# A change to a kernel

A Trainium2 kernel in raw Bass. Each change is traced through the code before it is run; then its result is given, and at the end why.

## The inputs

The reference program's inputs, by name, type and shape:

~~~text
x: float32 [4, 64, 256, 256]
L0_conv_kw1: float32 [1, 1, 8, 8, 2]
L0_conv_kw2: float32 [1, 1, 8, 8, 2]
L0_conv_qw1: float32 [1, 1, 8, 8, 2]
L0_conv_qw2: float32 [1, 1, 8, 8, 2]
L0_conv_vw1: float32 [1, 1, 8, 8, 2]
L0_conv_vw2: float32 [1, 1, 8, 8, 2]
L0_conv_mix_w1: float32 [1, 1, 32, 32, 2]
L0_conv_mix_w2: float32 [1, 1, 32, 32, 2]
L0_conv_mix_bias: float32 [1]
L0_conv_mix_skip_w: float32 [1, 1]
L0_conv_mix_skip_b: float32 [1]
L0_conv_mix_norm_w: float32 [1]
L0_conv_mix_norm_b: float32 [1]
L0_conv_norm1_w: float32 [1]
L0_conv_norm1_b: float32 [1]
L0_conv_an_w: float32 [1]
L0_conv_an_b: float32 [1]
L0_conv_norm2_w: float32 [1]
L0_conv_norm2_b: float32 [1]
L0_conv_mon_w: float32 [1]
L0_conv_mon_b: float32 [1]
~~~

## The kernel

This version passes the check below. Parts that the changes do not touch are left out, as marked.

~~~python
import numpy as np
from contextlib import ExitStack
import concourse.bass as bass
from concourse import mybir
B, IMGS, H, W = 4, 64, 256, 256
GROUPS, GW = 32, 8
HC = WC = 2
NU, NV = 64, 32
LU, LV = 17, 8
LOW = LU * LV
U0 = 8
PAIRS, QUADS, NG = IMGS // 2, IMGS // 4, IMGS // 8
TABLES = 17
LAG = 3
RING = 4
# ... lines 16 to 23 stand in the diff
SCALARS = 9
SC_N1W, SC_N1B, SC_AW, SC_N2W, SC_K, SC_MW, SC_OW, SC_AB, SC_OB = range(SCALARS)
U_ORDER = np.concatenate([np.arange(-8, 9), np.arange(9, 32), np.arange(-32, -8)])
def place(image):
    return 4 * (image // 4) + 2 * (image % 2) + image // 2 % 2
def tables():
    p = np.arange(128)
    u = U_ORDER
    ang = lambda a, b: 2 * np.pi * ((np.outer(a, b)) % 256) / 256
    fwd = np.zeros((128, HC, 2, NU))
    for a in range(HC):
        h = 2 * p + a
        fwd[:, a, 0], fwd[:, a, 1] = np.cos(ang(h, u)), np.sin(ang(h, u))
    gw = np.zeros((128, WC, 2, 2, NV))
    for c in range(WC):
        w = c * 128 + p
        co, si = np.cos(ang(w, np.arange(NV))), np.sin(ang(w, np.arange(NV)))
        gw[:, c, 0, 0], gw[:, c, 0, 1] = co, -si
        gw[:, c, 1, 0], gw[:, c, 1, 1] = -si, -co
# ... lines 43 to 45 left out
    v, w = np.arange(NV), np.arange(W)
    both = np.where(v == 0, 1, 2)[:, None]
    inv_w = np.tile(np.concatenate([both * np.cos(ang(v, w)), -both * np.sin(ang(v, w))]), (2, 1))
    stand = np.arange(IMGS)
    group_of = (p[:, None] // GW == np.arange(16)[None, :])
    side = (stand[:, None] // 2 % 2 == p[None, :] // 64)
    pair = (2 * (stand[:, None] // 4) + stand[:, None] % 2 == np.arange(PAIRS)[None, :])
    rows = np.stack([p % 64 != NV, p % 64 == 0, -1.0 * (p % 64 == NV), p % 64 != U0, p < 64, p >= 64]
# ... lines 54 to 56 left out
    turn = np.zeros((2, 2, NV, 2, 2, NV))
    for v in range(NV):
# ... lines 59 to 62 left out
    return {"t_fwd": f(fwd), "t_w": f(gw), "t_inv_h": f(inv_h), "t_inv_w": f(inv_w),
            "t_group": f(group_of), "t_eye": f(np.eye(IMGS)), "t_side": f(side), "t_pair": f(pair),
            "t_mirror": f(mirror), "t_turn": f(turn), "t_rows": f(rows), "t_sel": f(p[:, None] % GROUPS == np.arange(GROUPS)[None, :])}
def spectral_block(nc, x, mix_re, mix_im, mix_mirror, low_w, low_mix, scalars,
# ... lines 67 to 73 left out
    with ctx:
# ... lines 75 to 79 left out
        Y = sb("Y", [128, WC, 2, IMGS, NU])
        SQ = sb("SQ", [128, RING, HC * W])
        T = sb("T", [128, 4, W])
        QP = sb("QP", [128, QRING, GROUPS])
        FWD = sb("FWD", [128, HC, 128])
        GWT = sb("GWT", [128, WC, 2, 2, NV])
        GWR = sb("GWR", [128, WC, 2, 2, NV])
        TURN = sb("TURN", [128, 128])
        INVH = sb("INVH", [128, 2, H])
        INVW = sb("INVW", [128, W])
# ... lines 90 to 95 left out
        SEL = sb("SEL", [128, GROUPS])
# ... lines 97 to 102 left out
        MIX = sb("MIX", [128, 2, NV])
        OMEGA = sb("OMEGA", [128, NV])
# ... lines 105 to 108 left out
        ALPHA = sb("ALPHA", [128, 2, 8, GROUPS])
        STA = sb("STA", [IMGS, 64])
        MR = sb("MR", [128, 6, GROUPS])
# ... lines 112 to 115 left out
        S = Y[:, 0, 0, :, :].rearrange("p (q t j) n -> p q t j n", t=2, j=2)
# ... lines 117 to 130 left out
        late = Y[0:IMGS, 1, 1, :, :].rearrange("p i u -> p (i u)")
        A, MA, D = (low3(late[:, 64 * i:64 * i + 2 * LOW], 2) for i in (16, 24, 32))
        EI = late[:, 64 * 32 + 2 * LOW:64 * 32 + 2 * LOW + IMGS]
# ... lines 134 to 140 left out
        MRE, MIM, MMIR = af[:, 0:NV], af[:, NV:2 * NV], af[:, 2 * NV:2 * NV + 2]
# ... lines 142 to 147 left out
        psY = [bank(f"psY{i}") for i in range(2)]
# ... lines 149 to 151 left out
        psM = [psY[0], psY[1], psP[2]]
# ... lines 153 to 167 left out
        y_kept = sem("y_kept")
# ... lines 169 to 199 left out
        powers = sem("powers")
        powers_weighted = sem("powers_weighted")
        energy_part = sem("energy_part")
        mode_weighted = sem("mode_weighted")
# ... lines 204 to 211 left out
        c2_kept = sem("c2_kept")
# ... lines 213 to 215 left out
        d_added = sem("d_added")
# ... lines 217 to 219 left out
        vector_alpha = sem("vector_alpha")
        x_scaled = sem("x_scaled")
        t_made = sem("t_made")
        t_kept = sem("t_kept")
        synth_made = sem("synth_made")
        out_made = sem("out_made")
        def by_vector(b, i):
            return b == B - 1 and i % 4 == 3 and i >= 16
        def scaled_by_pool(b, n):
            return 64 * b + n - (max(n // 4 - 4, 0) if b == B - 1 else 0)
        def second(b):
            return LAG if b < B - 1 else 1
        def out_bank(b, n):
            return (psP + [psB])[n % 4]
        def second_bank(b):
            return psY[1] if b < B - 1 else psY[0]
        def coef_bank(b, part):
            return second_bank(b) if part else psT[1]
        def low_bank(b, part):
# ... lines 239 to 245 stand in the diff
            return AHEADf[n // 4][:, n % 4, :] if nb and n < AHEAD else Xf[:, n, :]
        def image_in(nb, n):
            return (ahead_in[n // 4], 16 * nb) if nb and n < AHEAD else (loaded(n), 16 * nb + 16)
        def loaded(n):
            return load_first[n // 2] if n % 2 == 0 and n // 2 in HALVED else load_done[n // 2]
        def over(ap, dims):
            return bass.AP(ap.tensor, ap.offset, [list(ap.ap[0])] + dims)
        x_v = x.rearrange("b c (p a) w -> b p c (a w)", a=HC)
        out_v = out.rearrange("b c (p a) w -> b p c (a w)", a=HC)
        block = ctx.enter_context(nc.Block())
        @block.sync
        def _(sp):
            def load_images(nb, n0, n1, done):
                sp.dma_start(Xf[:, n0:n1, :], x_v[nb, :, n0:n1, :]).then_inc(done, 16)
            def store_images(b, n0, n1, done):
                sp.wait_ge(out_made, 64 * b + n1)
                sp.dma_start(out_v[b, :, n0:n1, :], Xf[:, n0:n1, :]).then_inc(done, 16)
            def load(nb, q):
                if q in HALVED:
# ... lines 265 to 284 left out
            small = [(GWT[:, :, :, :, :].rearrange("p a b n v -> p (a b n v)"), t_w), (flat(INVH[:, :, :]), t_inv_h),
                     (INVW[:, :], t_inv_w), (GROUP[:, :], t_group), (EYE[:, :], t_eye), (SEL[:, :], t_sel),
# ... lines 287 to 294 left out
            def batch(b, more):
                if more:
                    sp.wait_ge(products, 8 * b + 5)
                    sp.dma_start(AHEADf[0], x_v[b + 1, :, 0:4, :]).then_inc(ahead_in[0], 16)
                    sp.wait_ge(energy_part, 10 * b + 8)
                    sp.dma_start(AHEADf[1], x_v[b + 1, :, 4:8, :]).then_inc(ahead_in[1], 16)
                for q in range(PAIRS):
                    store(b, q)
                    if more and q > AHEAD // 2:
                        reload(b + 1, q - 1)
                if more:
# ... lines 306 to 308 left out
            for b in range(B):
                batch(b, b < B - 1)
            for q in range(PAIRS):
                sp.wait_ge(store_done[q], 16 * B)
            for q in HALVED:
                sp.wait_ge(store_first[q], 16 * B)
        @block.tensor
        def _(pe):
            mm = nc.tensor.matmul
            def forward(nb, p):
                if not (isinstance(nb, int) and nb == 0 and p < 2):
                    pe.wait_ge(y_kept, 32 * nb + p - 1)
                for i in range(2):
                    pe.wait_ge(*image_in(nb, 2 * p + i))
                    for c in range(WC):
                        for a in range(HC):
                            last = mm(psY[p % 2][:, (2 * i + c) * 128:(2 * i + c + 1) * 128],
# ... lines 326 to 328 left out
            def add_squares(nb, k):
                if nb:
                    pe.wait_ge(t_kept, 32 * (nb - 1) + min(2 * (k + LAG + 1) + 2, 32))
# ... lines 332 to 334 left out
            def raw_modes(b, m, steps):
                for step in steps:
                    c, k = step // 2, step % 2
                    for t in range(2):
                        last = mm(psR[m % 2][64 * t:64 * t + 64, :], GWR[:, c, k, :, :].rearrange("p r v -> p (r v)"),
                                  Y[:, c, k, 16 * m + 8 * t:16 * m + 8 * t + 8, :],
                                  start=step == 0, stop=step == 3)
                    if step == 3:
                        last.then_inc(raw_made, 1)
            def turn_modes(b, m):
# ... lines 345 to 347 left out
                for pair in range(4):
                    for t in range(2):
                        rows = slice(64 * t, 64 * t + 64)
                        last = mm(over(psM[(2 * m + t) % 3][:, 64 * pair:64 * pair + 1], [[256, 2], [1, 64]]),
# ... lines 352 to 354 left out
            def inverse_h(b, q):
                for n, (q0, q1) in enumerate(PIECES):
                    if q == q0:
                        pe.wait_ge(s_ready, 3 * b + n + 1)
                if q:
                    pe.wait_ge(t_kept, 32 * b + 2 * q)
                for part in range(2):
                    for h in range(2):
                        rows = slice(64 * h, 64 * (h + 1))
                        last = mm(psT[h][:, 0:H],
                                  S[rows, q, part, :, :].rearrange("p j n -> p (j n)"),
                                  INVH[rows, part, :], start=part == 0, stop=part == 1)
                last.then_inc(t_made, 1)
            def inverse_w(b, s):
                pe.wait_ge(t_kept, 32 * b + s + 1)
                if s == 1:
                    pe.wait_ge(d_added, 6 * b + 4)
                if s > 1:
                    pe.wait_ge(out_made, 64 * b + 2 * s - 2)
                for a in range(HC):
                    for i in range(2):
                        rows = slice(64 * i, 64 * (i + 1))
                        last = mm(out_bank(b, 2 * s + i)[:, W * a:W * (a + 1)], T[rows, s % 4, 128 * a:128 * (a + 1)],
                                  INVW[rows, :], start=True, stop=True)
# ... lines 379 to 385 stand in the diff
                pe.wait_ge(coef_made, 2 * b + part + 1)
                mm(coef_bank(b, part)[:, 320:416], SIDE[:, :], RC, start=True, stop=True)
                mm(coef_bank(b, part)[:, 416:480], ONES[0:IMGS, :], E2, start=True, stop=True).then_inc(coef_spread, 1)
            def turn_low(b, part):
                j0, j1 = (0, 4 * SPLIT) if part == 0 else (4 * SPLIT, 32)
                pe.wait_ge(d_made, 2 * b + part + 1)
                for r in range(2):
                    for v in range(LV):
                        vals = D[:, r, :].rearrange("p (u v) -> p u v", v=LV)[:, :, v]
                        col = LV * r + v
                        for h in range(2):
                            last = mm(low_bank(b, part)[64 * h:64 * h + LU, col:16 * (j1 - j0):16], vals, EI[:, 2 * j0 + h:2 * j1:2],
                                      start=True, stop=True)
                last.then_inc(d_turned, 1)
            def warm(n):
                for _ in range(n):
                    mm(psZ[0][:, 0:256], ONES[:, :], FWD[:, :, :].rearrange("p a n -> p (a n)"), start=True, stop=True)
            def attend(b):
                warm(WARM[0])
                pe.wait_ge(totals_in, b + 1)
                mm(psTot[:, 0:64], ONES[:, :], TOT, start=True, stop=True).then_inc(totals_made, 1)
                for c in range(WC):
                    mm(psSta[0:IMGS, 16 * c:16 * (c + 1)], Y[:, c, 0, :, U0], GROUP[:, :], start=True, stop=True)
                pe.wait_ge(pad_made, b + 1)
                mm(psSta[0:IMGS, 32:64], PAD, SEL[:, :], start=True, stop=True).then_inc(sums_made, 1)
                warm(WARM[1])
                pe.wait_ge(scaled_w, 4 * b + 2)
# ... lines 413 to 422 left out
                raw_modes(b, 0, (0,))
# ... lines 424 to 428 left out
                raw_modes(b, 0, (1, 2, 3))
                raw_modes(b, 1, (0,))
                pe.wait_ge(qk_ready, b + 1)
                for n in range(8):
                    o, size = (72, 64) if n // 4 else (0, 72)
                    src = QKV[:, (n % 4) // 2, n % 2, o:o + size]
                    last = nc.tensor.transpose(psQ[0:size, 64 * n:64 * (n + 1)], src, EYE[:, :])
                last.then_inc(qk_turned, 1)
                turn_modes(b, 0)
                pe.wait_ge(qk_kept, 2 * b + 2)
                for n in range(4):
                    size, q, k = ((72, n, 2 + n), (64, 2 + n, 4 + n))[n // 2]
                    last = mm(psB[0:IMGS, 256:320], QT[0:size, q, :], QT[0:size, k, :], start=n == 0, stop=n == 3)
                last.then_inc(logits_made, 1)
                raw_modes(b, 1, (1,))
                pe.wait_ge(probs_made, b + 1)
                nc.tensor.transpose(psB[0:IMGS, 320:384], PR[:, 0, :], EYE[:, :]).then_inc(probs_turned, 1)
                pe.wait_ge(probs_kept, b + 1)
                mm(psA[0:IMGS, 0:2 * LOW], PR[:, 1, :], QKV[:, 2, :, :].rearrange("p r n -> p (r n)"),
                   start=True, stop=True).then_inc(att_made, 1)
                raw_modes(b, 1, (2, 3))
                raw_modes(b, 2, (0,))
# ... lines 451 to 463 stand in the diff
                    if new:
                        if u == LAG:
                            pe.wait_ge(mode_weighted, 8 * b + 8)
# ... lines 467 to 475 stand in the diff
                        add_squares(b + 1, u - LAG - 1)
                    if u < QUADS:
# ... lines 478 to 492 stand in the diff
            for n in range(6):
                mm(psZ[0][:, 0:128], ONES[:, :], ONES[:, :], start=True, stop=True)
            pe.wait_ge(fwd_in, 16)
            for k in range(QUADS):
                forward(0, 2 * k)
                forward(0, 2 * k + 1)
                if k:
                    add_squares(0, k - 1)
            pe.wait_ge(tables_in, 16 * TABLES)
            add_squares(0, QUADS - 1)
            pe.wait_ge(setup_done, 1)
            for b in range(B):
                attend(b)
                produce(b, b < B - 1)
        @block.scalar
        def _(act):
            def keep_y(nb, p):
                act.wait_ge(y_made, 32 * nb + p + 1)
                i0 = place(2 * p)
                nc.scalar.activation(Y[:, :, :, i0:i0 + 3:2, :].rearrange("p c k i u -> p i (c k) u"),
                                     psY[p % 2][:, :].rearrange("p (i n u) -> p i n u", i=2, u=NU), ACT.Copy)\
                    .then_inc(y_kept, 1)
# ... lines 515 to 519 left out
            def keep_raw(b, m):
                act.wait_ge(raw_made, 4 * b + m + 1)
                nc.scalar.activation(raw_of(m), psR[m % 2][:, :], ACT.Copy).then_inc(raw_kept, 1)
            def mode_powers(b, g):
                act.wait_ge(modes_made, 8 * b + g + 1)
                nc.scalar.activation(pow_of(g), psM[g % 3][:, 0:256].rearrange("p (j n) -> p j n", j=4),
                                     ACT.Square).then_inc(powers, 1)
            def turn(q0, q1, v1):
                nc.scalar.activation(S[:, q0:q1, 1, :, 0:v1], S[:, q0:q1, 0, :, NV:NV + v1], ACT.Copy)
                return nc.scalar.activation(S[:, q0:q1, 1, :, NV:NV + v1], S[:, q0:q1, 0, :, 0:v1], ACT.Copy, scale=-1.0)
            def turn_group(b, g):
                act.wait_ge(products, 8 * b + g + 1)
                turn(2 * g, 2 * g + 2, NV).then_inc(turned, 1)
            def keep_t(b, p):
                if p in (0, 4 * SPLIT):
                    act.wait_ge(scl_kept, 4 * b + (2 if p == 0 else 4))
                act.wait_ge(t_made, 16 * b + p // 2 + 1)
                if p >= 4:
                    act.wait_ge(synth_made, 64 * b + 2 * p - 6)
                nc.scalar.activation(T[:, p % 4, :], psT[p % 2][:, 0:H], ACT.Identity,
                                     bias=BIA[:, p:p + 1], scale=SCL[:, p:p + 1]).then_inc(t_kept, 1)
            def vector_alphas(b, part):
                if part == 0:
                    act.wait_ge(mode_weighted, 8 * b + 8)
# ... lines 544 to 550 stand in the diff
            def add_one(b, g):
                act.wait_ge(alpha_made, 8 * b + g + 1)
                al = ALPHA[:, g % 2, :, :].rearrange("p i g -> p (i g)")
                nc.scalar.activation(al, al, ACT.Identity, bias=ONES[:, 0:1], scale=1.0).then_inc(one_added, 1)
            def root(b, part):
                act.wait_ge(var_made, 2 * b + part + 1)
                nc.scalar.activation(IM[:, 29:30], IM[:, 28:29], ACT.Sqrt).then_inc(root_made, 1)
            def low_piece(b, n):
                act.wait_ge(d_added, 6 * b + 2 * n + 2)
                turn(*PIECES[n], LV).then_inc(s_ready, 1)
            def attend(b):
                act.wait_ge(gvar_made, b + 1)
                nc.scalar.activation(MR[:, 4, :], MR[:, 3, :], ACT.Sqrt).then_inc(groot_made, 1)
                act.wait_ge(z_raw, 2 * b + 1)
                nc.scalar.activation(ZT.rearrange("p (n i) -> p n i", n=8),
                                     psZ[0][:, :].rearrange("p (i n) -> p n i", n=8), ACT.Copy).then_inc(z_kept, 1)
                act.wait_ge(z_raw, 2 * b + 2)
                nc.scalar.activation(ZT0, psZ[1][0:64, 0:IMGS], ACT.Copy).then_inc(z_kept, 1)
                act.wait_ge(ivar_made, 3 * b + 1)
                nc.scalar.activation(IM[:, 5:6], IM[:, 4:5], ACT.Sqrt).then_inc(iroot_made, 1)
                nc.scalar.activation(IM[:, 21:22], IM[:, 20:21], ACT.Exp)
                keep_raw(b, 0)
                act.wait_ge(qk_turned, b + 1)
                for n in range(2):
                    size = (72, 64)[n]
# ... lines 576 to 621 stand in the diff
                    if 0 < u < QUADS:
# ... lines 623 to 645 stand in the diff
                square(0, 2 * p + 1)
                keep_y(0, p)
            for b in range(B):
                attend(b)
                produce(b, b < B - 1)
        @block.gpsimd
        def _(pool):
            P = nc.gpsimd
            n_table = [0]
            def setup(ins):
                ins.then_inc(setup_pool, 1)
                n_table[0] += 1
                pool.wait_ge(setup_pool, n_table[0])
            def table(out, a, s1, s2, op0, op1=None):
                return P.tensor_scalar(out, a, s1, s2, op0) if op1 is None else \
                    P.tensor_scalar(out, a, s1, s2, op0, op1)
            def scalar_tables():
                k, mw = SC[:, SC_K:SC_K + 1], SC[:, SC_MW:SC_MW + 1]
                setup(P.tensor_tensor(KK[:, 0:1], mw, SC[:, SC_OW:SC_OW + 1], MUL))
# ... lines 665 to 671 left out
            def mixer_tables():
# ... lines 673 to 683 left out
                setup(P.tensor_copy(w3[:, 1:NV], MRE[:, 1:NV]))
# ... lines 685 to 721 left out
            def weigh(b, g):
                pool.wait_ge(powers, 8 * b + g + 1)
                v = pow_of(g).rearrange("p j (r v) -> p j r v", r=2)
                P.tensor_tensor(v, v, over(OMEGA[:, 0:1], [[0, 4], [0, 2], [1, NV]]), MUL).then_inc(powers_weighted, 1)
            def add_products(b, g):
                pool.wait_ge(mode_weighted, 8 * b + g + 1)
                w = weighted_of(g)
                P.tensor_tensor(S[:, 2 * g:2 * g + 2, 0, :, :].rearrange("p q j n -> p q (j n)"),
                                w[:, 0, :].rearrange("p (q n) -> p q n", q=2),
                                w[:, 1, :].rearrange("p (q n) -> p q n", q=2), ADD).then_inc(products, 1)
            def mix_low(b):
                d2 = TMP[:, 1, :, :]
                low_w = lambda r: over(LM[:, r, 0:1], [[0, 2], [1, LOW]])
                pool.wait_ge(att_kept, b + 1)
                pool.wait_ge(raw_made, 4 * b + 2)
                P.tensor_tensor(MA, ATT, low_w(0), MUL).then_inc(low_mixed, 1)
                P.tensor_tensor(d2, ATT[:, ::-1, :], low_w(1), MUL).then_inc(low_mixed, 1)
                P.tensor_copy(A, ATT).then_inc(low_mixed, 1)
                pool.wait_ge(low_mixed, 5 * b + 3)
                for r, op in enumerate((SUB, ADD)):
                    P.tensor_tensor(MA[:, r, :], MA[:, r, :], d2[:, r, :], op).then_inc(low_mixed, 1)
            def alphas(b, g):
                if g in (0, SPLIT):
                    pool.wait_ge(c2_kept, 2 * b + 1 + (g > 0))
                P.tensor_tensor(ALPHA[:, g % 2, :, :], over(MR[:, 5, 0:1], [[0, 8], [1, GROUPS]]),
                                over(C2[:, 8 * g:8 * g + 1], [[1, 8], [0, GROUPS]]), MUL).then_inc(alpha_made, 1)
            def scale_x(b, i):
                if b and i < AHEAD:
                    pool.wait_ge(loaded(i), 16 * b + 16)
                v = X[:, i, :, :].rearrange("p a (g j) -> p a g j", j=GW)
# ... lines 752 to 771 stand in the diff
                        if i == 8 * g and g < NG - 1:
                            if b or g:
                                pool.wait_ge(x_scaled, scaled_by_pool(b, 8 * g))
                            alphas(b, g + 1)
                        if i == 4 * LAG + 12 and b < B - 1:
                            pool.wait_ge(coef_made, 2 * b + 2)
                        if i in behind:
                            weigh(b, behind[i])
                            add_products(b, behind[i])
                        if not by_vector(b, i):
                            scale_x(b, i)
            pool.wait_ge(setup_vec, 3)
            pool.wait_ge(tables_in, 16 * TABLES)
            scalar_tables()
            mixer_tables()
            low_tables()
            for b in range(B):
                batch(b)
        @block.vector
        def _(dve):
# ... lines 792 to 824 left out
            def sum_squares(nb, p):
# ... lines 826 to 828 left out
                for n in (2 * p, 2 * p + 1):
                    dve.wait_ge(squared, 64 * nb + n + 1)
                    V.tensor_reduce(QP[:, 4 * (k % 2) + place(n) % 4, :],
                                    SQ[:, n % RING, :].rearrange("p (a g j) -> p g a j", a=HC, j=GW),
                                    AX.XY, ADD).then_inc(q_summed, 1)
            def weigh_modes(b, g):
                dve.wait_ge(powers, 8 * b + g + 1)
                tt(weighted_of(g).rearrange("p t (n v) -> p t n v", v=NV),
                   psM[g % 3][:, :].rearrange("p (t n v) -> p t n v", t=2, v=NV),
                   over(MIX[:, 0, 0:1], [[NV, 2], [0, 8], [1, NV]]), MUL).then_inc(mode_weighted, 1)
            def fold_powers(b, g):
                dve.wait_ge(powers_weighted, 8 * b + g + 1)
                V.tensor_reduce(FP[:, 4 * g:4 * g + 4], pow_of(g), AX.X, ADD).then_inc(energy_part, 1)
            def attend(b):
                dve.wait_ge(y_kept, 32 * b + 32)
# ... lines 844 to 849 left out
                tt(PAD.rearrange("p (k i) -> p k i", i=4), over(psS[:, 0:1], [[1, 16], [0, 4]]),
                   over(ROWS[:, 6:7], [[0, 16], [1, 4]]), MUL).then_inc(pad_made, 1)
                dve.wait_ge(totals_made, b + 1)
                n_g = 1.0 / (IMGS * H * GW)
                m, q, v, ve, rt, r = (MR[:, n, :] for n in (0, 1, 2, 3, 4, 5))
                step(ts(MR[:, 0:2, :].rearrange("p n g -> p (n g)"), psTot[:, 0:64], n_g, None, MUL))
# ... lines 856 to 860 left out
                step(tt(OWN.rearrange("p (n c g) -> p n c g", n=2, c=WC),
                        over(MR[:, 0, 0:1], [[5 * GROUPS, 2], [16, WC], [1, 16]]),
                        over(GROUP[:, 0:1], [[0, 2], [0, WC], [1, 16]]), MUL))
# ... lines 864 to 876 left out
                mr, rr = MR[0:IMGS, 0, 0:32], MR[0:IMGS, 5, 0:32]
                step(ts(t[0], mr, float(H * GW), None, MUL))
# ... lines 879 to 905 left out
                def weights(n0, n1):
                    n, dst, t = n1 - n0, QKV[:, n0:n1, :, :], TMP[:, 0:n1 - n0, :, :]
                    do(tt(dst, over(LW[:, n0, 0, 0:1], [[2 * LOW, n], [0, 2], [1, LOW]]),
                          over(AT[:, 1, 0:1], [[0, n], [LOW, 2], [1, LOW]]), MUL))
                    do(tt(t, over(LW[:, n0, 1, 0:1], [[2 * LOW, n], [0, 2], [1, LOW]]),
                          over(AT[:, 0, 0:1], [[0, n], [LOW, 2], [1, LOW]]), MUL))
                    wait_link()
                    return tt(dst, dst, t, ADD)
                weights(0, 2).then_inc(qk_ready, 1)
                dve.wait_ge(qk_ready, b + 1)
                do(weights(2, 3))
                dve.wait_ge(logits_made, b + 1)
                step(V.tensor_reduce(im(7), psB[0:IMGS, 256:320], AX.X, ALU.max))
                ts(im(8), im(7), -LOGIT_SCALE, None, MUL).then_inc(max_made, 1)
                do(ts(XL2, XL.rearrange("p r n -> p (r n)"), 2.0, None, MUL))
                dve.wait_ge(exp_made, b + 1)
                step(V.reciprocal(im(10), im(9)))
                ts(PR[:, 0, :], PR[:, 0, :], im(10), None, MUL).then_inc(probs_made, 1)
                do(tt(XO, XL, over(OLOW[:, 0:1], [[0, 2], [1, LOW]]), MUL))
                dve.wait_ge(probs_turned, b + 1)
# ... lines 926 to 933 stand in the diff
                dve.wait_ge(att_kept, b + 1)
                wait_link()
                do(dot(DUMP, ATT, low3(XL2, 2), 2.0, im(15)))
                dve.wait_ge(iroot_made, 3 * b + 2)
                step(V.reciprocal(im(13), im(5)))
                step(ts(im(13), im(13), sc(SC_AW), None, MUL))
                step(stt(im(14), im(11), im(13), im(15), MUL, ADD))
                step(stt(im(14), im(14), im(13), im(2), MUL, ADD))
                ts(im(4), im(14), 0.0, EPS, ALU.max, ADD).then_inc(ivar_made, 1)
                do(ts(im(17), im(14), 0.0, kk(1), ALU.max, MUL))
                do(dot(DUMP, ATT, XO, 2.0, im(27)))
                do(dot(QKV[:, 1, :, :], QKV[:, 0, :, :], over(OLOW[:, 0:1], [[0, 2], [1, LOW]]), 1.0, im(30)))
                wait_link()
                step(stt(im(30), im(30), im(13), im(27), MUL, ADD))
                step(stt(im(30), im(30), im(13), im(26), MUL, ADD))
                do(ts(im(30), im(30), im(17), None, ADD))
                dve.wait_ge(iroot_made, 3 * b + 3)
                step(V.reciprocal(im(16), im(22)))
                do(ts(im(23), im(16), kk(2), None, MUL))
# ... lines 953 to 962 stand in the diff
                weigh_modes(b, 3)
                deviations(b, 0)
                do(ts(EI, EYE[:, :], im(13), None, MUL))
                coefficients(b, 0)
# ... lines 967 to 980 stand in the diff
                dve.wait_ge(energy_sum, 2 * b + part + 1)
                step(ts(im(28), coef_bank(b, part)[0:IMGS, 496:497], im(30), 0.0, ADD, ALU.max))
                ts(im(28), im(28), im(24), EPS * EPS, MUL, ADD).then_inc(var_made, 1)
            def coefficients(b, part):
                dve.wait_ge(root_made, 2 * b + part + 1)
                step(V.reciprocal(im(31), im(29)))
                do(ts(im(32), im(31), im(23), 1.0, MUL, ADD))
                do(ts(im(33), im(31), im(25), kk(5), MUL, ADD))
                do(ts(RC[:, 0:32], PAIR[:, :], im(31), im(16), MUL, MUL))
                wait_link()
                do(ts(im(34), im(32), im(29), im(22), MUL, MUL))
                do(ts(RC[:, 32:64], PAIR[:, :], im(33), None, MUL))
                do(ts(RC[:, 64:96], PAIR[:, :], im(32), None, MUL))
                step(ts(E2, EYE[:, :], im(32), None, MUL))
                V.memset(im(35), 0.0).then_inc(coef_made, 1)
            def low_outputs(b, part):
                if part == 0:
                    dve.wait_ge(low_mixed, 5 * b + 5)
                stt(D, A, im(34), MA, MUL, ADD).then_inc(d_made, 1)
            def keep_spread(b, part):
                p0, p1 = ((0, 4 * SPLIT), (4 * SPLIT, PAIRS))[part]
                ps = coef_bank(b, part)
                dve.wait_ge(coef_spread, 2 * b + part + 1)
                do(ts(BIA[:, p0:p1], ps[:, 352 + p0:352 + p1], ROWS[:, 1:2], None, MUL))
                ts(SCL[:, p0:p1], ps[:, 320 + p0:320 + p1], ROWS[:, 0:1], None, MUL).then_inc(scl_kept, 1)
                wait_link()
                stt(BIA[:, p0:p1], ps[:, 384 + p0:384 + p1], ROWS[:, 2:3], BIA[:, p0:p1], MUL, ADD).then_inc(scl_kept, 1)
                V.tensor_copy(C2[:, 2 * p0:2 * p1], ps[:, 416 + 2 * p0:416 + 2 * p1]).then_inc(c2_kept, 1)
            def add_low(b, n):
                q0, q1 = PIECES[n]
                base = 0 if n < 2 else q0
                dve.wait_ge(d_turned, 2 * b + 1 + (n > 1))
                dve.wait_ge(turned, 8 * b + q1 // 2)
                for h in range(2):
                    rows = slice(64 * h, 64 * h + LU)
                    s = S[rows, q0:q1, 0, :, :].rearrange("p q j (r v) -> p q (j r) v", r=2)[:, :, :, 0:LV]
                    d = low_bank(b, n > 1)[rows, 32 * (q0 - base):32 * (q1 - base)].rearrange("p (q n v) -> p q n v", n=4, v=LV)
                    tt(s, s, d, ADD).then_inc(d_added, 1)
# ... lines 1019 to 1025 stand in the diff
                    dve.wait_ge(x_scaled, scaled_by_pool(b, n) + 1)
                dve.wait_ge(synth_made, 64 * b + n + 1)
                tt(v, v, out_bank(b, n)[:, :], ADD).then_inc(out_made, 1)
# ... lines 1029 to 1037 stand in the diff
                        if u != QUADS - 1:
                            sum_squares(b + 1, 2 * (u - LAG) + 1)
# ... lines 1040 to 1058 stand in the diff
            dve.wait_ge(tables_in, 16 * TABLES)
            dve.wait_ge(setup_done, 1)
            for b in range(B):
                attend(b)
                produce(b, b < B - 1)
def kernel(x, L0_conv_kw1, L0_conv_kw2, L0_conv_qw1, L0_conv_qw2, L0_conv_vw1, L0_conv_vw2, L0_conv_mix_w1,
           L0_conv_mix_w2, L0_conv_mix_bias, L0_conv_mix_skip_w, L0_conv_mix_skip_b, L0_conv_mix_norm_w,
           L0_conv_mix_norm_b, L0_conv_norm1_w, L0_conv_norm1_b, L0_conv_an_w, L0_conv_an_b, L0_conv_norm2_w,
           L0_conv_norm2_b, L0_conv_mon_w, L0_conv_mon_b):
    import concourse.bacc as bacc
    from concourse.bass_utils import run_bass_kernel_spmd
    def low(w1, w2):
        w1, w2 = np.asarray(w1)[0, 0], np.asarray(w2)[0, 0]
        rows = np.concatenate([w2, w1, np.zeros((1,) + w1.shape[1:], w1.dtype)])
        return rows.transpose(2, 0, 1).reshape(-1)
    low_w = np.concatenate([low(L0_conv_qw1, L0_conv_qw2), low(L0_conv_kw1, L0_conv_kw2),
                            low(L0_conv_vw1, L0_conv_vw2)])
    w1, w2 = np.asarray(L0_conv_mix_w1)[0, 0], np.asarray(L0_conv_mix_w2)[0, 0]
    by_u = {u: (w1[u] if u >= 0 else w2[u + 32]) for u in range(-32, 32)}
# ... lines 1078 to 1095 left out
    out = nc.dram_tensor("out", (B, IMGS, H, W), mybir.dt.float32, kind="ExternalOutput").ap()
# ... lines 1097 to 1099 left out
~~~

## The check

Each version is built for the chip and then run in the instruction-level simulator with its race detector on. The run must end, and the outputs must be finite and agree with the reference within bounds. A version can fail by a data race, a semaphore race, a deadlock, NaN or inf, wrong values, a read of memory that it has not written, or a refusal by the build. The simulator fills memory that was never written with NaN and refuses most reads of bytes that still belong to an earlier tile.

## Change 1, to the kernel above

~~~diff
--- before.py
+++ after.py
@@ -16,8 +16,8 @@
 QRING = 8
 AHEAD = 8
 HALVED = (0, PAIRS - 2, PAIRS - 1)
-SPLIT = 5
-WARM = (2, 4)
+SPLIT = 4
+WARM = (2, 3)
 PIECES = ((0, 2), (2, 2 * SPLIT), (2 * SPLIT, QUADS))
 EPS = 1e-5
 LOGIT_SCALE = float(64 * 64) * 64.0
@@ -239,7 +239,7 @@
             return second_bank(b) if part else psB
         def factors(n):
             q = n // 4 - 4
-            return psY[1][:, GROUPS * q:GROUPS * q + 1] if q < 6 else psY[0][:, GROUPS * (q - 6):GROUPS * (q - 6) + 1]
+            return psY[1][:, GROUPS * q:GROUPS * q + 1] if q < 4 else psY[0][:, GROUPS * (q - 4):GROUPS * (q - 4) + 1]
         def image(nb, n):
             return AHEADx[n // 4][:, n % 4, :, :] if nb and n < AHEAD else X[:, n, :, :]
         def flat_image(nb, n):
@@ -379,7 +379,7 @@
                         if a == HC - 1:
                             last.then_inc(synth_made, 1)
             def energy(b, part):
-                pe.wait_ge(energy_part, 10 * b + (6, 10)[part])
+                pe.wait_ge(energy_part, 10 * b + (5, 10)[part])
                 mm(coef_bank(b, part)[0:IMGS, 496:497], FPH, ONES[:, 0:1],
                    start=True, stop=True).then_inc(energy_sum, 1)
             def spread(b, part):
@@ -451,13 +451,14 @@
                 turn_modes(b, 1)
                 raw_modes(b, 2, (1, 2, 3))
                 raw_modes(b, 3, (0,))
+                energy(b, 0)
                 turn_modes(b, 2)
-                raw_modes(b, 3, (1, 2, 3))
-                energy(b, 0)
+                raw_modes(b, 3, (1, 2))
                 spread(b, 0)
                 turn_low(b, 0)
+                raw_modes(b, 3, (3,))
+                inverse_h(b, 0)
                 turn_modes(b, 3)
-                inverse_h(b, 0)
             def produce(b, more):
                 for u in range(QUADS + (LAG if more else 0)):
                     new = more and u >= LAG
@@ -467,9 +468,9 @@
                         forward(b + 1, 2 * (u - LAG))
                         if u == LAG + 1:
                             pe.wait_ge(var_made, 2 * b + 2)
-                        if u == LAG + 4:
+                        if u == LAG + 2:
                             pe.wait_ge(c2_kept, 2 * b + 2)
-                        if u == LAG + 5:
+                        if u == LAG + 3:
                             pe.wait_ge(d_added, 6 * b + 6)
                         forward(b + 1, 2 * (u - LAG) + 1)
                     if new and u > LAG:
@@ -478,15 +479,17 @@
                         inverse_w(b, 2 * u)
                         if u + 1 < QUADS:
                             inverse_h(b, u + 1)
-                        if new and u in (LAG, LAG + 3, LAG + 4):
+                        if new and u in (LAG, LAG + 2):
                             pe.wait_ge(y_kept, 32 * (b + 1) + 2 * (u - LAG) + 2)
                         if u == second(b):
                             energy(b, 1)
-                        if u == second(b) + 3:
-                            spread(b, 1)
-                        if u == second(b) + 4:
+                        if u == second(b) + 2:
                             turn_low(b, 1)
                         inverse_w(b, 2 * u + 1)
+                        if u == second(b) + 1:
+                            if new:
+                                pe.wait_ge(y_kept, 32 * (b + 1) + 2 * (u - LAG) + 2)
+                            spread(b, 1)
                 if more:
                     add_squares(b + 1, QUADS - 1)
             pe.wait_ge(setup_vec, 1)
@@ -544,7 +547,7 @@
                 else:
                     act.wait_ge(d_added, 6 * b + 6)
                     act.wait_ge(powers, 8 * b + 8)
-                for i in ((19, 23, 27, 31, 35, 39), (43, 47, 51, 55, 59, 63))[part]:
+                for i in ((19, 23, 27, 31), (35, 39, 43, 47, 51, 55, 59, 63))[part]:
                     last = nc.scalar.activation(over(factors(i), [[1, GROUPS]]), MR[:, 5, :], ACT.Identity,
                                                 bias=ONES[:, 0:1], scale=C2[:, place(i):place(i) + 1])
                 last.then_inc(vector_alpha, 1)
@@ -576,46 +579,46 @@
                     nc.scalar.activation(QT[0:size, 4 * n:4 * n + 4, :].rearrange("p n i -> p (n i)"),
                                          psQ[0:size, 256 * n:256 * (n + 1)], ACT.Copy).then_inc(qk_kept, 1)
                 mode_powers(b, 0)
+                mode_powers(b, 1)
                 act.wait_ge(max_made, b + 1)
                 nc.scalar.activation(PR[:, 0, :], psB[0:IMGS, 256:320], ACT.Exp, bias=IM[:, 8:9],
                                      scale=LOGIT_SCALE, accum_out=IM[:, 9:10]).then_inc(exp_made, 1)
                 nc.scalar.activation(IM[:, 21:22], IM[:, 20:21], ACT.Sqrt)
-                for k in range(2):
-                    p = 64 * k + NV
-                    nc.scalar.activation(INVW[p:p + 1, :].rearrange("p (g j) -> p g j", j=GW),
-                                         over(MR[p:p + 1, 1, 0:32], [[1, 32], [0, GW]]), ACT.Copy)
                 act.wait_ge(att_made, b + 1)
                 nc.scalar.activation(QKV[:, 0, :, :].rearrange("p r n -> p (r n)"), psA[0:IMGS, 0:2 * LOW], ACT.Square,
                                      accum_out=IM[:, 18:19])
                 nc.scalar.activation(QKV[:, 1, 0, 0:2 * LU], psA[0:IMGS, 0:2 * LOW:LV], ACT.Square,
                                      accum_out=IM[:, 19:20]).then_inc(att_squared, 1)
                 nc.scalar.activation(ATT.rearrange("p r n -> p (r n)"), psA[0:IMGS, 0:2 * LOW], ACT.Copy).then_inc(att_kept, 1)
-                mode_powers(b, 1)
                 def norm_root(m):
                     act.wait_ge(ivar_made, 3 * b + 2 + m)
                     nc.scalar.activation(IM[:, 5 + 17 * m:6 + 17 * m], IM[:, 4:5], ACT.Sqrt).then_inc(iroot_made, 1)
                 norm_root(0)
-                turn_group(b, 0)
                 keep_raw(b, 1)
                 norm_root(1)
+                turn_group(b, 0)
                 mode_powers(b, 2)
+                mode_powers(b, 3)
                 turn_group(b, 1)
-                mode_powers(b, 3)
+                for k in range(2):
+                    p = 64 * k + NV
+                    nc.scalar.activation(INVW[p:p + 1, :].rearrange("p (g j) -> p g j", j=GW),
+                                         over(MR[p:p + 1, 1, 0:32], [[1, 32], [0, GW]]), ACT.Copy)
                 keep_raw(b, 2)
                 turn_group(b, 2)
+                root(b, 0)
                 mode_powers(b, 4)
-                root(b, 0)
                 turn_group(b, 3)
-                mode_powers(b, SPLIT)
-                turn_group(b, 4)
+                mode_powers(b, 5)
                 keep_raw(b, 3)
                 add_one(b, 0)
                 low_piece(b, 0)
-                mode_powers(b, SPLIT + 1)
                 keep_t(b, 0)
                 keep_t(b, 1)
                 low_piece(b, 1)
-                turn_group(b, SPLIT)
+                turn_group(b, 4)
+                mode_powers(b, 6)
+                turn_group(b, 5)
             def produce(b, more):
                 for u in range(QUADS + (LAG if more else 0)):
                     new = more and u >= LAG
@@ -623,23 +626,23 @@
                         keep_t(b, 2 * u)
                         keep_t(b, 2 * u + 1)
                     if u == 0:
-                        mode_powers(b, SPLIT + 2)
+                        mode_powers(b, 7)
                     if u < 2 * NG - 2 and u % 2 == 0:
                         add_one(b, u // 2 + 1)
-                    if not more and u in (2, second(b) + 5):
+                    if not more and u in (2, 6):
                         vector_alphas(b, int(u > 2))
                     if u in (second(b), second(b) + 1):
-                        turn_group(b, SPLIT + 1 + u - second(b))
-                    if u == second(b) + 4:
+                        turn_group(b, 6 + u - second(b))
+                    if u == LAG + 4:
                         act.wait_ge(d_made, 2 * b + 2)
-                    if u == second(b) + 5:
+                    if u == second(b) + 3:
                         low_piece(b, 2)
                     if new:
                         for p in (2 * (u - LAG), 2 * (u - LAG) + 1):
                             square(b + 1, 2 * p)
                             square(b + 1, 2 * p + 1)
                             keep_y(b + 1, p)
-                    if u == second(b) + 1:
+                    if u == second(b):
                         root(b, 1)
             for p in range(PAIRS):
                 square(0, 2 * p)
@@ -752,20 +755,21 @@
                 al = over(ALPHA[:, i // 8 % 2, place(i) % 8, 0:1], [[0, HC], [1, GROUPS], [0, GW]])
                 P.tensor_tensor(v, v, al, MUL).then_inc(x_scaled, 1)
             def batch(b):
-                for g in range(2):
-                    weigh(b, g)
-                    add_products(b, g)
+                weigh(b, 0)
+                weigh(b, 1)
+                add_products(b, 0)
+                add_products(b, 1)
                 mix_low(b)
                 weigh(b, 2)
+                weigh(b, 3)
                 add_products(b, 2)
-                weigh(b, 3)
+                add_products(b, 3)
                 weigh(b, 4)
-                add_products(b, 3)
+                alphas(b, 0)
                 add_products(b, 4)
-                weigh(b, SPLIT)
-                alphas(b, 0)
-                add_products(b, SPLIT)
-                behind = {2: SPLIT + 1, 8 if b < B - 1 else 3: SPLIT + 2}
+                weigh(b, 5)
+                add_products(b, 5)
+                behind = {2: 6, 8 if b < B - 1 else 3: 7}
                 for g in range(NG):
                     pool.wait_ge(one_added, 8 * b + g + 1)
                     for i in range(8 * g, 8 * g + 8):
@@ -926,8 +930,9 @@
                 V.tensor_copy(PR[:, 1, :], psB[0:IMGS, 320:384]).then_inc(probs_kept, 1)
                 wait_link()
                 do(ts(XL2[:, ::LV], XL2[:, ::LV], 0.5, None, MUL))
+                weigh_modes(b, 0)
+                weigh_modes(b, 1)
                 do(dot(DUMP, XO, XL, 1.0, im(26)))
-                weigh_modes(b, 0)
                 dve.wait_ge(att_squared, b + 1)
                 step(stt(im(11), im(18), 2.0, im(19), MUL, SUB))
                 ts(im(4), im(11), EPS, None, ADD).then_inc(ivar_made, 1)
@@ -953,10 +958,8 @@
                 step(ts(im(24), im(16), sc(SC_N2W), None, MUL))
                 do(ts(im(24), im(24), im(24), kk(3), MUL, MUL))
                 do(ts(im(25), im(23), im(0), -1.0, MUL, MUL))
-                fold_powers(b, 0)
-                weigh_modes(b, 1)
                 weigh_modes(b, 2)
-                for g in range(1, SPLIT):
+                for g in range(SPLIT):
                     fold_powers(b, g)
                 wait_link()
                 halve_energies(b, 0)
@@ -967,14 +970,13 @@
                 low_outputs(b, 0)
                 weigh_modes(b, 4)
                 keep_spread(b, 0)
-                weigh_modes(b, SPLIT)
                 add_low(b, 0)
                 add_low(b, 1)
-                fold_powers(b, SPLIT)
-                weigh_modes(b, SPLIT + 1)
-                fold_powers(b, SPLIT + 1)
+                weigh_modes(b, 5)
+                fold_powers(b, 4)
+                fold_powers(b, 5)
             def halve_energies(b, part):
-                dve.wait_ge(energy_part, 10 * b + (5, 9)[part])
+                dve.wait_ge(energy_part, 10 * b + (4, 9)[part])
                 tt(FPH.rearrange("p (j h) -> p j h", h=2), over(FP[:, 0:1], [[1, 32], [0, 2]]), over(ROWS[:, 4:5], [[0, 32], [1, 2]]), MUL)\
                     .then_inc(energy_part, 1)
             def deviations(b, part):
@@ -1019,7 +1021,7 @@
             def finish(b, n):
                 v = Xf[:, n, :]
                 if by_vector(b, n):
-                    dve.wait_ge(vector_alpha, 1 + (n >= 40))
+                    dve.wait_ge(vector_alpha, 1 + (n >= 32))
                     xs = X[:, n, :, :].rearrange("p a (g j) -> p a g j", j=GW)
                     step(tt(xs, xs, over(factors(n), [[0, HC], [1, GROUPS], [0, GW]]), MUL))
                 else:
@@ -1029,9 +1031,12 @@
             def produce(b, more):
                 for u in range(QUADS + (LAG if more else 0)):
                     if u == 0:
-                        weigh_modes(b, SPLIT + 2)
+                        weigh_modes(b, 6)
+                        fold_powers(b, 6)
+                    if u == 1:
+                        weigh_modes(b, 7)
                     if u == (2 if more else 1):
-                        fold_powers(b, SPLIT + 2)
+                        fold_powers(b, 7)
                         halve_energies(b, 1)
                     if more and u >= LAG:
                         sum_squares(b + 1, 2 * (u - LAG))
@@ -1040,19 +1045,18 @@
                     if u < QUADS:
                         for n in range(4 * u, 4 * u + 4):
                             finish(b, n)
-                            if n % 4 == (2 if more else 1):
-                                second_part(b, u, more)
+                            second_part(b, u, n % 4, 2 if more else 1)
                     if more and u == QUADS - 1:
                         sum_squares(b + 1, 2 * (u - LAG) + 1)
-            def second_part(b, u, more):
-                if u == second(b):
+            def second_part(b, u, i, late):
+                if (u, i) == (second(b), late):
                     deviations(b, 1)
-                if u == second(b) + (2 if more else 1):
+                if (u, i) == (second(b) + 1, 0):
                     coefficients(b, 1)
-                if u == second(b) + 3:
+                    low_outputs(b, 1)
+                if (u, i) == (second(b) + 1, 3):
                     keep_spread(b, 1)
-                    low_outputs(b, 1)
-                if u == second(b) + 4:
+                if (u, i) == (second(b) + 2, late):
                     add_low(b, 2)
             for p in range(PAIRS):
                 sum_squares(0, p)
~~~

### Trace

1. The hunks, in order.
 - `SPLIT` 5 to 4, `WARM` (2,4) to (2,3), hence `PIECES` = (0,2),(2,8),(8,16).
 - `factors`: four vectors in psY[1], eight in psY[0].
 - `energy` waits energy_part +5 for part 0.
 - PE `attend`: `energy(b, 0)` before `turn_modes(b, 2)`; `raw_modes(b, 3, (3,))` and `inverse_h(b, 0)` before `turn_modes(b, 3)`.
 - PE `produce`: c2_kept and d_added waits earlier; `spread(b, 1)` at second+1, `turn_low(b, 1)` at second+2.
 - `vector_alphas`: four and eight images.
 - ACT `attend`: mode powers, `turn_group`, `root` and INVW copies reordered.
 - ACT `produce`: `low_piece(b, 2)` at second+3, `root(b, 1)` at second.
 - Pool `batch`: weigh/add order; `behind = {2: 6, 8 if b < B - 1 else 3: 7}`.
 - DVE `attend`: weighings 0 and 1 early; folds 0 to 3 together; weighing 6 leaves `attend`.
 - `halve_energies` +4; `finish` threshold 32.
 - DVE `produce`: group 6 at u = 0, group 7 weighed at u = 1; `second_part` takes (u, i).

2. Does energy_part still count correctly? DVE folds 0..3 give 4, `halve_energies(b, 0)` waits 10b+4 and makes 5, and PE waits 5. Folds 4, 5, 6 make 6, 7, 8; fold 7 makes 9; the second halving waits 9 and makes 10. The sync wait `energy_part, 10 * b + 8` still means fold 6 is complete, as before. The counts agree.

3. Do the split sizes fit the PSUM? `turn_low(b, 1)` now covers j = 16..31, so it writes columns 0..255 of the second bank; coefficients begin at 320, and column 496 holds the energy. In the last batch the second bank is psY[0], where factors q = 4..11 occupy columns 0..255, but part 1 of `vector_alphas` waits `d_added, 6 * b + 6`, after the low values have been read. Factors 0..3 lie in psY[1], written after mode_weighted 8b+8. The image lists break at 32, as do C2 and `n >= 32`. No overlap.

4. Does early `energy(b, 0)` let EI or D overwrite Y still being read? EI and D occupy images 32..37 of Y[:,1,1], read by `raw_modes(b, 2)`. That call comes before `energy` on PE, and the Trainium skill's TensorE page says matmuls complete in program order. DVE waits energy_sum before EI. Images 48..63, read by the delayed step 3 of m = 3, are outside that range. Closed.

5. Does the attend chain make progress? ACT squares groups 0 and 1 after `turn_modes(b, 0)`; DVE weighs 0 and 1; Pool adds both. ACT squares 2 and 3 after turn group 0. Pool weighs 3 before `add_products(b, 2)`, so DVE folds 0..3 can end. Energy then releases deviations, root and coefficients. ACT runs root before `mode_powers(b, 4)`, whose source `turn_modes(b, 2)` precedes `spread` on PE. `keep_raw(b, 3)` has its raw_made from the step before `inverse_h(b, 0)`, and `low_piece(b, 0)` releases that call. No cycle there. The slot functions `pow_of` and `weighted_of` are left out, so their reuse is not decided here.

6. Second part for b = 0..2, second = 3. At u = 3 PE waits y_kept +2 and writes psY[1] column 496; at u = 4 `forward(b+1, 3)` waits var_made. The spread at the end of u = 4 waits y_kept +4; at u = 5 c2_kept guards `forward(b+1, 5)`. `turn_low` waits y_kept +6; at u = 6 d_added guards `forward(b+1, 7)`. ACT reaches image 16 of Y, where A lives, at u = 7 and waits d_made there. The reads and overwrites of psY[1] are ordered.

7. Now groups 6 and 7 at the start of `produce`. Can Pool and DVE await each other? Take b = 0 first: `behind` is {2: 6, 8: 7}. DVE at u = 0 runs `weigh_modes(b, 6)` (powers 7, from the end of ACT `attend`), then `fold_powers(b, 6)`, which needs Pool's weigh 6 at i = 2. Pool gets there after `scale_x` 0 and 1, whose alphas come from `add_one(b, 0)`. DVE finishes images 0..3 with Pool free to scale 2 and 3, then weighs 7 at u = 1. Pool needs that only at i = 8. This works.

8. The last batch, b = 3, has `behind = {2: 6, 3: 7}`. Pool at i = 2 weighs 6, and `add_products(b, 6)` waits mode_weighted 24+7 = 31, given by DVE at u = 0. It scales image 2, so x_scaled reaches 192+3 = 195.
 At i = 3 the lines `if i in behind: weigh(b, behind[i])` and `add_products(b, behind[i])` stand before `scale_x(b, i)`. Weigh 7 needs powers 32, which ACT can give at u = 0. Then `pool.wait_ge(mode_weighted, 8 * b + g + 1)` asks for 32.

9. Who gives increment 32? Only `weigh_modes(b, 7)`, now under `if u == 1`. Before it, DVE must run all of u = 0: `for n in range(4 * u, 4 * u + 4): finish(b, n)`, that is n = 0..3.
 `finish(3, 3)`: `by_vector` is false because 3 < 16, so it runs `dve.wait_ge(x_scaled, scaled_by_pool(b, n) + 1)`. `scaled_by_pool(3, 3)` = 192 + 3 - max(0 - 4, 0) = 195, so the wait is for 196. Increment 196 is Pool's `scale_x(3, 3)`, queued behind the wait for 32.

10. Could anything break the cycle? mode_weighted is incremented only in `weigh_modes`, once per group, eight per batch: it stands at 31. x_scaled is incremented only in `scale_x`: it stands at 195. Each wait is on its own engine's in-order instruction stream, so neither engine can pass it. The removed code weighed `SPLIT + 2` = 7 at u == 0, before any `finish`; the move to u = 1 removed that order. Pool's key 3 for the last batch was left in place.

11. Weighing: steps 2 to 6 show no certain earlier failure, and batches 0 to 2 have the later key 8. Step 9 is a cycle on every schedule in batch 3: DVE waits x_scaled 196 while Pool waits mode_weighted 32. The forecast is a run that never ends.

Verdict before the run: it deadlocks (chance of passing: 3 in 100).

### Result

The version failed with a data race.

~~~text
PsumBankConflict: PSUM bank conflict (core 0): PE WRITE(psP2) and the earlier DVE READ(psP2) both use PSUM bank 6, partitions 0-31, and nothing orders them: the earlier instruction is DVE instruction #179 and engine PE is only synchronized with DVE instructions through #178.
Prior Instruction I-6933 : DVE TensorTensor wait:S[powers]>=6 out=[dt.float32@Y_set+10752:[[16384, 128], [1, 512]]] in=[dt.float32@psP2_set:[[512, 128], [1, 512]], dt.float32@MIX_set:[[64, 128], [32, 2], [0, 8], [1, 32]]] op=AluOpType.mult  update:S[mode_weighted]++1
Current Instruction I-1209 :  PE Matmult wait:S[d_added]>=4 out=[dt.float32@psP2_set:[[512, 128], [1, 256]]] in=[dt.float32@INVW_set:[[256, 64], [1, 256]], dt.float32@T_set+256:[[1024, 64], [1, 128]]] start_tensor_calc=True stop_tensor_calc=True tile_size=(64, 128) tile_position=(0, 0) 
~~~

## Trying a fix

PE's `Matmult` (wait `S[d_added]>=4`, INVW, T_set+256) is `inverse_w(0, 1)`, writing `out_bank(0, 2)`, which is `psP[2]`. DVE's read (wait `S[powers]>=6`) is `weigh_modes(0, 5)`: `psM[5 % 3]` is `psP[2]` too. `add_low(b, 0)` and `add_low(b, 1)` give d_added 4; the change moved weighing 5 behind them, so that wait no longer covers it: PE knows DVE #178, not #179. `inverse_w` needs mode_weighted 8b+6 as well; waiting there keeps the new DVE order. Groups 6 and 7 use `psY`, guarded by the existing mode_weighted 8b+8 wait or by energy_part. The run stopped before batch 3, where steps 8 to 10 find a separate cycle from weighing 7's move to u = 1; key 4 lets Pool scale image 3 first.

~~~diff
--- before.py
+++ after.py
@@ -370,4 +370,5 @@
                 if s == 1:
                     pe.wait_ge(d_added, 6 * b + 4)
+                    pe.wait_ge(mode_weighted, 8 * b + 6)
                 if s > 1:
                     pe.wait_ge(out_made, 64 * b + 2 * s - 2)
@@ -770,5 +771,5 @@
                 weigh(b, 5)
                 add_products(b, 5)
-                behind = {2: 6, 8 if b < B - 1 else 3: 7}
+                behind = {2: 6, 8 if b < B - 1 else 4: 7}
                 for g in range(NG):
                     pool.wait_ge(one_added, 8 * b + g + 1)
~~~

Weighing 5 needs powers 6, which ACT gives before `low_piece(b, 0)`, so PE's added wait makes no cycle. In batch 3 Pool now gives x_scaled 196 before it asks for mode_weighted 32, and weighs group 7 for DVE's fold at u = 1. No semaphore count changes. The main risk is a later race hidden so far: storage reused in left-out lines, such as the `AHEADf` loads after products 5 now that fold 4 comes later. Chance of passing: 77 in 100.

The patched version failed with a data race.

~~~text
PsumBankConflict: PSUM bank conflict (core 0): DVE READ(psY0) and the earlier PE WRITE(psY0) both use PSUM bank 0, partitions 0-31, and nothing orders them: the earlier instruction is PE instruction #2375 and engine DVE is only synchronized with PE instructions through #2366. Two engines may not access one 2048-byte PSUM bank within the same 32-partition quadrant at the same time, reads included and whether or not their bytes overlap (here partitions 0-16 on PE and 0-127 on DVE): the bank is one single-ported RAM per partition and the hardware does not arbitrate. On trn2 the NEFF runs to completion and NRT reports TRAINIUM_NC_ERROR_TYPE_PSUM_COLLISION (NRT_EXEC_COMPLETED_WITH_ERR, code 1004), a colliding read can return corrupted data and a colliding Activation or DVE write is mostly dropped; measured for every pairing of a PE write, an Activation read or write and a DVE read or write in one block, clean across quadrants and across banks. Order the two with a semaphore wait, or put them on different banks. (neuron-cc's scheduler fences such pairs, in a pass concourse does not run; Ti
~~~

### A second try, on top of the first

The first try's patch held: the psP2 conflict is gone and batch 3 passes step 9's cycle; another fault now shows. The message is cut before its instruction lines. PE's write on partitions 0-16 is `turn_low` (`LU` is 17), and psY0 is its bank only for part 1 of batch 3. PE #2366 ends `spread(3, 1)`; `inverse_w(3, 6)` and `inverse_h(3, 7)` are four matmuls each, so #2375 opens `turn_low(3, 1)`. DVE's 128-partition read is `keep_spread(3, 1)`, after `finish(3, 11)`. `inverse_w(3, 6)` asks out_made only for images through 9, and d_made comes earlier. The change's `second_part` and PE hunks set this off. Batches 0 to 2 wait c2_kept before `forward`; the repair asks the same before `turn_low(b, 1)`, in every batch.

~~~diff
--- before.py
+++ after.py
@@ -486,4 +486,5 @@
                             energy(b, 1)
                         if u == second(b) + 2:
+                            pe.wait_ge(c2_kept, 2 * b + 2)
                             turn_low(b, 1)
                         inverse_w(b, 2 * u + 1)
~~~

c2_kept 2b+2 comes from the last instruction of `keep_spread(b, 1)`, after its reads of the bank. DVE gets there once `spread` and `inverse_w` of the step before have run, both earlier on PE, so the wait makes no cycle; batches 0 to 2 have already made it. Part 1 of `vector_alphas` still waits d_added 6b+6 before it writes psY0. What remains is a hazard late in batch 3 or in left-out lines. Chance of passing: 88 in 100.

The patched version passed the check.

The last run passes: both bank conflicts are gone, and batch 3 ends. The patched version was not run on a chip. Key 4 was never tried alone. In the second try `inverse_h(3, 7)` should read `inverse_h(3, 4)`: PE calls `inverse_h(b, u + 1)`, and `u` is 3 there; the count of four matmuls stands. The patch cures the faults: the `mode_weighted` wait orders PE after weighing 5, and `c2_kept` puts `turn_low(b, 1)` after `keep_spread(b, 1)`; batches 0 to 2 had that order already. Given up are those two overlaps and an earlier group 7 weighing by Pool in batch 3.

## Why change 1 failed

A wait covers a PSUM read only if it counts an increment at or after that read. The Trainium skill's PSUM page asks for engines to be kept apart by bank and quadrant; a collision raises an error and mostly gives the reader wrong data, so the output on a chip could be wrong (not run). In the starting kernel `weigh_modes(b, SPLIT)`, also group 5, stood ahead of both `add_low` calls.

The second conflict falls under the same rule. There `low_outputs(b, 1)` used to follow `keep_spread(b, 1)`, so `d_made` covered its reads of the bank.

The trace in hindsight. No step visited `psP2`. Step 1 noted that weighing 6 leaves `attend` but passed over group 5 moving behind `add_low`. Setting `psM = [psY[0], psY[1], psP[2]]` beside `out_bank` and `pe.wait_ge(d_added, 6 * b + 4)` would have shown the race.

Steps 8 to 10 are right by the code, but the first race came in batch 0, so that hang was not reached, and no run showed it: the first try moved the key before batch 3 could run. Step 11 therefore forecast the wrong failure: it found nothing certain before the hang.

Step 3 closed on disjoint columns, though the PSUM page forbids two engines in one bank and quadrant at the same time, whatever the columns. Step 6 traced only batches 0 to 2, where `c2_kept` stands before `forward`. Asking the same question of batch 3, which has no `forward`, would have found the second conflict before the first try.

To carry over. When a PSUM access moves past instructions whose semaphore another engine waits on, list every later access, reads included, by another engine to that bank and quadrant, in the last batch too, and check that a wait at or before it on that engine still counts an increment at or after the moved access. Disjoint columns of one bank do not close the question.
